# Expert (MoE) phase of the gated Flamingo kernel: deeper tile ring, a new stage order shared by the engines, and moved expert-index loads

A Trainium2 kernel in raw Bass, reviewed for correctness before it was run.

## The reference

~~~python
import numpy as np
import jax
import jax.numpy as jnp
def _softmax(x, axis=-1):
    return jax.nn.softmax(x, axis=axis)
def _gelu(x):
    return jax.nn.gelu(x, approximate=True)
def _silu(x):
    return jax.nn.silu(x)
def _sigmoid(x):
    return jax.nn.sigmoid(x)
def _layernorm(x, axis=-1, eps=1e-05):
    m = jnp.mean(x, axis=axis, keepdims=True)
    v = jnp.var(x, axis=axis, keepdims=True)
    return (x - m) / jnp.sqrt(v + eps)
def _scatter_add(tgt, idx, src, axis=0):
    return tgt.at[idx].add(src)
def _segment_sum(src, seg, n):
    return jax.ops.segment_sum(src, seg, n)
kernel_name = 'mk_flamingo_gated_d2_seqx_r4_d945dc'
def setup_inputs(seed: int=0):
    np.random.seed(seed)
    _w = jnp.asarray
    def _rec_inputs():
        import jax
        import jax.numpy as jnp
        _rk = jax.random.key(seed)
        x = 7.22e-05 + 1 * jax.random.normal(jax.random.fold_in(_rk, 1), (32, 256, 256), jnp.float32)
        _lenS = 256 - jax.random.randint(jax.random.fold_in(_rk, 7), (32,), 0, max(1, 256 // 4) + 1, jnp.int32)
        _lenS2 = 77 - jax.random.randint(jax.random.fold_in(_rk, 8), (32,), 0, max(1, 77 // 4) + 1, jnp.int32)
        _ctx_1024P = jax.random.normal(jax.random.fold_in(_rk, 11), (32, 16, 256), jnp.float32)
        _ctx_1024c = jax.random.dirichlet(jax.random.fold_in(_rk, 511), 0.3 * jnp.ones((16,), jnp.float32), (32, 77))
        _ctx_1024t = jnp.einsum('bsk,bkd->bsd', _ctx_1024c, _ctx_1024P)
        _ctx_1024t = _ctx_1024t * jax.lax.rsqrt(jnp.mean(jnp.square(_ctx_1024t)) + 1e-12) * 0.953939
        ctx_1024 = 4.14335e-05 + 0.999786 * (_ctx_1024t + 0.3 * jax.random.normal(jax.random.fold_in(_rk, 611), (32, 77, 256), jnp.float32))
        _g = jax.random.normal(jax.random.fold_in(_rk, 9001), (2, 2), jnp.float32)
        _g = jnp.sign(_g) * jnp.maximum(jnp.abs(_g), 1.0) + (_g == 0) * 1.0
        g_xattn = _g[0]
        g_ffn = _g[1]
        return (x, ctx_1024, g_xattn, g_ffn)
    x, ctx_1024, g_xattn, g_ffn = _rec_inputs()
    def _L0_xattn_setup():
        import jax, jax.numpy as jnp
        import numpy as np
        N_EMBD = 256
        N_HEAD = 16
        key = jax.random.key(seed)
        ks = jax.random.split(key, 8)
        C = N_EMBD
        s = 1.0 / np.sqrt(C)
        return {'x': jax.random.normal(ks[0], (8, 256, C), jnp.float32), 'encoder_output': jax.random.normal(ks[1], (8, 144, C), jnp.float32), 'Wq': jax.random.normal(ks[2], (C, C), jnp.float32) * s, 'bq': jnp.zeros((C,), jnp.float32), 'Wkv': jax.random.normal(ks[3], (2 * C, C), jnp.float32) * s, 'bkv': jnp.zeros((2 * C,), jnp.float32), 'Wo': jax.random.normal(ks[4], (C, C), jnp.float32) * s, 'bo': jnp.zeros((C,), jnp.float32)}
    _L0_xattn_all = _L0_xattn_setup()
    _L0_xattn_in = {k: v for k, v in _L0_xattn_all.items() if k in ('Wq', 'bq', 'Wkv', 'bkv', 'Wo', 'bo')}
    del _L0_xattn_all
    def _L0_ffn_setup():
        import jax, jax.numpy as jnp
        import numpy as np
        B, N, D = (4, 512, 256)
        SPARSITY = 0.01
        key = jax.random.key(seed)
        k1, k2, k3 = jax.random.split(key, 3)
        x = jax.random.normal(k1, (B, N, D), dtype=jnp.float32)
        spatial = jax.random.normal(k2, (D, D), dtype=jnp.float32) * 0.02
        freq = jnp.fft.fft(spatial, axis=-1)
        k = int(D * SPARSITY)
        mag = jnp.abs(freq)
        kth = jax.lax.top_k(mag, k)[0][:, -1:]
        w_sparse = jnp.where(mag >= kth, freq, 0.0 + 0j)
        bias = jax.random.normal(k3, (D,), dtype=jnp.float32) * 0.01
        return {'x': x, 'w_freq_real': jnp.real(w_sparse).astype(jnp.float32), 'w_freq_imag': jnp.imag(w_sparse).astype(jnp.float32), 'bias': bias}
    _L0_ffn_all = _L0_ffn_setup()
    _L0_ffn_in = {k: v for k, v in _L0_ffn_all.items() if k in ('w_freq_real', 'w_freq_imag', 'bias')}
    del _L0_ffn_all
    def _L1_xattn_setup():
        import math
        import jax, jax.numpy as jnp
        import numpy as np
        NUM_BUCKETS = 32
        MAX_DISTANCE = 128
        NUM_HEADS = 16
        def _relative_position_bucket_bidirectional(relative_position):
            nb = NUM_BUCKETS // 2
            buckets = (relative_position > 0).astype(jnp.int32) * nb
            rp = jnp.abs(relative_position)
            max_exact = nb // 2
            is_small = rp < max_exact
            rp_safe = jnp.maximum(rp, 1)
            large = max_exact + (jnp.log(rp_safe.astype(jnp.float32) / max_exact) / math.log(MAX_DISTANCE / max_exact) * (nb - max_exact)).astype(jnp.int32)
            large = jnp.minimum(large, nb - 1)
            return buckets + jnp.where(is_small, rp, large)
        def compute_bias(rel_bias, tgt_len, src_len):
            ctx = jnp.arange(tgt_len)[:, None]
            mem = jnp.arange(src_len)[None, :]
            buckets = _relative_position_bucket_bidirectional(mem - ctx)
            values = rel_bias[buckets]
            return jnp.transpose(values, (2, 0, 1))[None]
        key = jax.random.key(seed)
        ks = jax.random.split(key, 7)
        B, S, D = (4, 512, 256)
        s = 1.0 / math.sqrt(D)
        return {'query_states': jax.random.normal(ks[0], (B, S, D), jnp.float32), 'key_value_states': jax.random.normal(ks[1], (B, S, D), jnp.float32), 'wq': jax.random.normal(ks[2], (D, D), jnp.float32) * s, 'wk': jax.random.normal(ks[3], (D, D), jnp.float32) * s, 'wv': jax.random.normal(ks[4], (D, D), jnp.float32) * s, 'wo': jax.random.normal(ks[5], (D, D), jnp.float32) * s, 'rel_bias': jax.random.normal(ks[6], (NUM_BUCKETS, NUM_HEADS), jnp.float32)}
    _L1_xattn_all = _L1_xattn_setup()
    _L1_xattn_in = {k: v for k, v in _L1_xattn_all.items() if k in ('wq', 'wk', 'wv', 'wo', 'rel_bias')}
    del _L1_xattn_all
    def _L1_ffn_setup():
        import jax, jax.numpy as jnp
        import numpy as np
        DIM = 256
        NUM_EXPERTS = 8
        TOP_K = 2
        HIDDEN = 4 * DIM // TOP_K
        BS, SLEN = (1, 512)
        def _moe(x, gate_w, w_up, w_down, expert_bias):
            bs, slen, dim = x.shape
            xf = x.reshape(-1, dim)
            scores = jax.nn.sigmoid(xf @ gate_w.T)
            biased = scores + expert_bias
            _, sel = jax.lax.top_k(biased, TOP_K)
            top_scores = jnp.take_along_axis(scores, sel, axis=-1)
            def body(acc, ew):
                e, wu, wd = ew
                w_t = jnp.sum(jnp.where(sel == e, top_scores, 0.0), axis=-1)
                xe = xf * w_t[:, None]
                h = jnp.square(jax.nn.relu(xe @ wu.T))
                return (acc + h @ wd.T, None)
            out0 = jnp.zeros_like(xf)
            out, _ = jax.lax.scan(body, out0, (jnp.arange(NUM_EXPERTS), w_up, w_down))
            return out.reshape(bs, slen, dim)
        key = jax.random.key(seed)
        k0, k1, k2, k3 = jax.random.split(key, 4)
        x = jax.random.normal(k0, (BS, SLEN, DIM), dtype=jnp.float32)
        gate_w = jax.random.normal(k1, (NUM_EXPERTS, DIM), dtype=jnp.float32) * 0.02
        w_up = jax.random.normal(k2, (NUM_EXPERTS, HIDDEN, DIM), dtype=jnp.float32) * 0.02
        w_down = jax.random.normal(k3, (NUM_EXPERTS, DIM, HIDDEN), dtype=jnp.float32) * 0.02
        expert_bias = jnp.zeros((NUM_EXPERTS,), dtype=jnp.float32)
        return {'x': x, 'gate_w': gate_w, 'w_up': w_up, 'w_down': w_down, 'expert_bias': expert_bias}
    _L1_ffn_all = _L1_ffn_setup()
    _L1_ffn_in = {k: v for k, v in _L1_ffn_all.items() if k in ('gate_w', 'w_up', 'w_down', 'expert_bias')}
    del _L1_ffn_all
    return {'x': x, 'ctx_1024': ctx_1024, 'g_xattn': g_xattn, 'g_ffn': g_ffn, 'L0_xattn_Wq': _L0_xattn_in['Wq'], 'L0_xattn_bq': _L0_xattn_in['bq'], 'L0_xattn_Wkv': _L0_xattn_in['Wkv'], 'L0_xattn_bkv': _L0_xattn_in['bkv'], 'L0_xattn_Wo': _L0_xattn_in['Wo'], 'L0_xattn_bo': _L0_xattn_in['bo'], 'L0_ffn_w_freq_real': _L0_ffn_in['w_freq_real'], 'L0_ffn_w_freq_imag': _L0_ffn_in['w_freq_imag'], 'L0_ffn_bias': _L0_ffn_in['bias'], 'L1_xattn_wq': _L1_xattn_in['wq'], 'L1_xattn_wk': _L1_xattn_in['wk'], 'L1_xattn_wv': _L1_xattn_in['wv'], 'L1_xattn_wo': _L1_xattn_in['wo'], 'L1_xattn_rel_bias': _L1_xattn_in['rel_bias'], 'L1_ffn_gate_w': _L1_ffn_in['gate_w'], 'L1_ffn_w_up': _L1_ffn_in['w_up'], 'L1_ffn_w_down': _L1_ffn_in['w_down'], 'L1_ffn_expert_bias': _L1_ffn_in['expert_bias']}
def reference(x, ctx_1024, g_xattn, g_ffn, L0_xattn_Wq, L0_xattn_bq, L0_xattn_Wkv, L0_xattn_bkv, L0_xattn_Wo, L0_xattn_bo, L0_ffn_w_freq_real, L0_ffn_w_freq_imag, L0_ffn_bias, L1_xattn_wq, L1_xattn_wk, L1_xattn_wv, L1_xattn_wo, L1_xattn_rel_bias, L1_ffn_gate_w, L1_ffn_w_up, L1_ffn_w_down, L1_ffn_expert_bias):
    import jax
    import jax.numpy as jnp
    def _L0_xattn_ref(x, encoder_output, Wq, bq, Wkv, bkv, Wo, bo):
        import jax, jax.numpy as jnp
        import numpy as np
        N_EMBD = 256
        N_HEAD = 16
        B, T, C = x.shape
        I = encoder_output.shape[1]
        H, D = (N_HEAD, C // N_HEAD)
        q = jnp.einsum('btc,oc->bto', x, Wq) + bq
        kv = jnp.einsum('bic,oc->bio', encoder_output, Wkv) + bkv
        k, v = (kv[..., :C], kv[..., C:])
        q = q.reshape(B, T, H, D).transpose(0, 2, 1, 3)
        k = k.reshape(B, I, H, D).transpose(0, 2, 1, 3)
        v = v.reshape(B, I, H, D).transpose(0, 2, 1, 3)
        att = jnp.einsum('bhtd,bhid->bhti', q, k) * (1.0 / np.sqrt(D))
        att = jax.nn.softmax(att, axis=-1)
        y = jnp.einsum('bhti,bhid->bhtd', att, v)
        y = y.transpose(0, 2, 1, 3).reshape(B, T, C)
        return jnp.einsum('btc,oc->bto', y, Wo) + bo
    def _L0_ffn_ref(x, w_freq_real, w_freq_imag, bias):
        import jax, jax.numpy as jnp
        import numpy as np
        B, N, D = (4, 512, 256)
        SPARSITY = 0.01
        w = jax.lax.complex(w_freq_real, w_freq_imag)
        x_freq = jnp.fft.fft(x, axis=-1)
        y_freq = jnp.einsum('bnd,do->bno', x_freq, w)
        y = jnp.real(jnp.fft.ifft(y_freq, axis=-1))
        return y + bias
    def _L1_xattn_ref(query_states, key_value_states, wq, wk, wv, wo, rel_bias):
        import math
        import jax, jax.numpy as jnp
        import numpy as np
        NUM_BUCKETS = 32
        MAX_DISTANCE = 128
        NUM_HEADS = 16
        def _relative_position_bucket_bidirectional(relative_position):
            nb = NUM_BUCKETS // 2
            buckets = (relative_position > 0).astype(jnp.int32) * nb
            rp = jnp.abs(relative_position)
            max_exact = nb // 2
            is_small = rp < max_exact
            rp_safe = jnp.maximum(rp, 1)
            large = max_exact + (jnp.log(rp_safe.astype(jnp.float32) / max_exact) / math.log(MAX_DISTANCE / max_exact) * (nb - max_exact)).astype(jnp.int32)
            large = jnp.minimum(large, nb - 1)
            return buckets + jnp.where(is_small, rp, large)
        def compute_bias(rel_bias, tgt_len, src_len):
            ctx = jnp.arange(tgt_len)[:, None]
            mem = jnp.arange(src_len)[None, :]
            buckets = _relative_position_bucket_bidirectional(mem - ctx)
            values = rel_bias[buckets]
            return jnp.transpose(values, (2, 0, 1))[None]
        B, T, D = query_states.shape
        S = key_value_states.shape[1]
        H = NUM_HEADS
        dh = D // H
        def shape(x, L):
            return jnp.transpose(x.reshape(B, L, H, dh), (0, 2, 1, 3))
        q = shape(query_states @ wq, T)
        k = shape(key_value_states @ wk, S)
        v = shape(key_value_states @ wv, S)
        bias = compute_bias(rel_bias, T, S)
        scores = jnp.einsum('bhtd,bhsd->bhts', q, k) + bias
        weights = jax.nn.softmax(scores, axis=-1)
        attn = jnp.einsum('bhts,bhsd->bhtd', weights, v)
        attn = jnp.transpose(attn, (0, 2, 1, 3)).reshape(B, T, D)
        return attn @ wo
    def _L1_ffn_ref(x, gate_w, w_up, w_down, expert_bias):
        import jax, jax.numpy as jnp
        import numpy as np
        DIM = 256
        NUM_EXPERTS = 8
        TOP_K = 2
        HIDDEN = 4 * DIM // TOP_K
        BS, SLEN = (1, 512)
        def _moe(x, gate_w, w_up, w_down, expert_bias):
            bs, slen, dim = x.shape
            xf = x.reshape(-1, dim)
            scores = jax.nn.sigmoid(xf @ gate_w.T)
            biased = scores + expert_bias
            _, sel = jax.lax.top_k(biased, TOP_K)
            top_scores = jnp.take_along_axis(scores, sel, axis=-1)
            def body(acc, ew):
                e, wu, wd = ew
                w_t = jnp.sum(jnp.where(sel == e, top_scores, 0.0), axis=-1)
                xe = xf * w_t[:, None]
                h = jnp.square(jax.nn.relu(xe @ wu.T))
                return (acc + h @ wd.T, None)
            out0 = jnp.zeros_like(xf)
            out, _ = jax.lax.scan(body, out0, (jnp.arange(NUM_EXPERTS), w_up, w_down))
            return out.reshape(bs, slen, dim)
        return _moe(x, gate_w, w_up, w_down, expert_bias)
    x = x + jnp.tanh(g_xattn[0]) * _L0_xattn_ref(_layernorm(x, axis=-1), ctx_1024, L0_xattn_Wq, L0_xattn_bq, L0_xattn_Wkv, L0_xattn_bkv, L0_xattn_Wo, L0_xattn_bo)
    x = x + jnp.tanh(g_ffn[0]) * _L0_ffn_ref(_layernorm(x, axis=-1), L0_ffn_w_freq_real, L0_ffn_w_freq_imag, L0_ffn_bias)
    x = x + jnp.tanh(g_xattn[1]) * _L1_xattn_ref(_layernorm(x, axis=-1), ctx_1024, L1_xattn_wq, L1_xattn_wk, L1_xattn_wv, L1_xattn_wo, L1_xattn_rel_bias)
    x = x + jnp.tanh(g_ffn[1]) * _L1_ffn_ref(_layernorm(x, axis=-1), L1_ffn_gate_w, L1_ffn_w_up, L1_ffn_w_down, L1_ffn_expert_bias)
    return x
_drawn_inputs = setup_inputs
def setup_inputs(seed=0):
    import zlib
    import numpy as np
    out = dict(_drawn_inputs(seed))
    spreads = {'g_ffn': (-1.0, 0.6),
     'L0_xattn_bq': (0.0, 0.411),
     'L0_xattn_bkv': (0.0, 0.1),
     'L0_xattn_bo': (0.0, 0.1),
     'L1_ffn_expert_bias': (0.0, 0.629)}
    factors = {'L0_ffn_bias': 7.749, 'L1_ffn_gate_w': 5.239, 'L1_ffn_w_up': 4.305, 'L1_ffn_w_down': 3.957}
    for name, (base, spread) in spreads.items():
        noise = np.random.default_rng([zlib.crc32(name.encode()), seed]).standard_normal(out[name].shape)
        drawn = base * np.exp(spread * noise) if base else spread * noise
        out[name] = jnp.asarray(drawn.astype(out[name].dtype))
    for name, factor in factors.items():
        out[name] = (out[name] * factor).astype(out[name].dtype)
    return out
~~~

## The kernel before

This version passed the check below.

Parts that the change does not touch are left out, as marked.

~~~python
import math
from contextlib import ExitStack, contextmanager
import numpy as np
import concourse.bass as bass
from concourse import mybir
F32, F32R, BF16 = mybir.dt.float32, mybir.dt.float32r, mybir.dt.bfloat16
U32, I32 = mybir.dt.uint32, mybir.dt.int32
ALU, ACT, AX = mybir.AluOpType, mybir.ActivationFunctionType, mybir.AxisListType
P = 128
B, T, D = 32, 256, 256
S = 77
H, DH = 16, 16
G, HG = 2, 8
NC, NK = T // P, D // P
S0, S1 = 64, S - 64
NJ = HG // 2
MAIN, REST = HG * S0, HG * S1
KEYS = MAIN + REST
VW = DH + 1
GV = HG * VW
E, HID = 8, 512
NH = HID // P
TOK = B * T
PAIRS = B // 2
CAP = TOK + P
IDLE = E * CAP
NT = 2 * TOK // P + E
DEEP = 4
ROW = D + 1
EPS = 1e-5
LINE = T + S - 1
TURNS = ("t0", "a0", "t1", "t2", "a1", "t3")
def buckets(distance):
    nb, most = 16, 128
    rp = np.abs(distance)
    exact = nb // 2
    ratio = np.log(np.maximum(rp, 1).astype(np.float32) / np.float32(exact))
    large = exact + (ratio / np.float32(math.log(most / exact)) * np.float32(nb - exact)).astype(np.int32)
    return (distance > 0) * nb + np.where(rp < exact, rp, np.minimum(large, nb - 1))
def constants():
    p = np.arange(P)
    ident = np.eye(P)
    head_of_dim = p[:, None] // DH == np.arange(HG)
    head_of_rest = p[:, None] // S1 == np.arange(HG)
    expand = np.zeros((HG, KEYS))
    for h in range(HG):
        expand[h, h * S0:(h + 1) * S0] = 1
        expand[h, MAIN + h * S1:MAIN + (h + 1) * S1] = 1
    before = p[:, None] < p[None, :]
    k = np.arange(LINE)
    hot = np.zeros((32, LINE))
    hot[buckets(S - 1 - k), k] = 1
    a = 2 * np.pi * (np.outer(np.arange(D), np.arange(D)) % D) / D
    f = np.float32
    return {
        "c_ident": ident.astype(f), "c_head_of_dim": head_of_dim.astype(f), "c_head_of_rest": head_of_rest.astype(f),
        "c_expand": expand.astype(f), "c_before": before.astype(f), "c_hot": hot.astype(f),
        "c_cos": np.cos(a).astype(f), "c_sin": np.sin(a).astype(f),
    }
WQ0, WK0, WO0, WQ1, WK1, WO1, WF, WV0, WV1 = range(9)
WQ, WK, WO = (WQ0, WQ1), (WK0, WK1), (WO0, WO1)
def build(nc, a, out):
    acc = out
    sorted_rows = nc.dram_tensor("sorted_rows", [IDLE + P, ROW], F32, kind="Internal").ap()
    bias_line = nc.dram_tensor("bias_line", [H, LINE], F32, kind="Internal").ap()
    keep = ExitStack()
    part1 = ExitStack()
    part2 = ExitStack()
    def sbuf(ctx, name, shape, dt=F32):
        return ctx.enter_context(nc.sbuf_tensor(name, shape, dt))
    with keep:
        sems = {}
        def sem(name):
            if name not in sems:
                sems[name] = keep.enter_context(nc.semaphore(name))
            return sems[name]
        bank = [keep.enter_context(nc.psum_tensor(f"bank{i}", [P, 512], F32)) for i in range(5, 8)]
        sc = keep.enter_context(nc.psum_tensor("scores", [P, 5, 512], F32))
        bankA, bankB, bankC = bank
        ident = sbuf(keep, "ident", [P, P])
        run = sbuf(keep, "run", [P, E])
        token_id = sbuf(keep, "token_id", [P, NC])
        gates = sbuf(keep, "gates", [P, 4])
        first_row = sbuf(keep, "first_row", [P, E])
        tile_table = sbuf(keep, "tile_table", [1, 2 * NT], I32)
        sb1 = lambda name, shape, dt=F32: sbuf(part1, name, shape, dt)
        w_hi = sb1("w_hi", [P, 9, NK, D], F32R)
        w_lo = sb1("w_lo", [P, 9, NK, D], F32R)
        wg_hi = sb1("wg_hi", [P, NK, E], F32R)
        wg_lo = sb1("wg_lo", [P, NK, E], F32R)
        wg_raw = sb1("wg_raw", [P, NK, E])
        head_of_dim = sb1("head_of_dim", [P, HG])
        head_of_rest = sb1("head_of_rest", [P, HG])
        expand = sb1("expand", [HG, KEYS], F32R)
        ident_b = sb1("ident_b", [P, P], BF16)
        ident_r = sb1("ident_r", [P, P], F32R)
        before_b = sb1("before_b", [P, P], BF16)
        ones_b = sb1("ones_b", [P, P], BF16)
        iota_e = sb1("iota_e", [P, E])
        bq = sb1("bq", [P, G])
        bk = sb1("bk", [P, 2, G])
        bv_row = sb1("bv_row", [P, D])
        bo_row = sb1("bo_row", [P, D])
        ffn_row = sb1("ffn_row", [P, D])
        eb_row = sb1("eb_row", [P, E])
        table = sb1("table", [32, H])
        rows_each = sb1("rows_each", [P, NC])
        half_power = sb1("half_power", [P, NC])
        bias_hi = sb1("bias_hi", [P, G, NJ + 1, T], F32R)
        bias_lo = sb1("bias_lo", [P, G, NJ + 1, T], F32R)
        bias_t = sb1("bias_t", [P, NC, G, KEYS], BF16)
        x = [sb1(f"x{u}", [P, NC, D]) for u in range(2)]
        xn = [sb1(f"xn{u}", [P, NC, D]) for u in range(2)]
        x_end = sb1("x_end", [P, NC, D])
        xr = sb1("xr", [P, NC, D])
        stats = [sb1(f"stats{u}", [P, NC, 6]) for u in range(2)]
        mv = [sb1(f"mv{u}", [P, NC, 2]) for u in range(2)]
        var = [sb1(f"var{u}", [P, NC]) for u in range(2)]
        rstd = [sb1(f"rstd{u}", [P, NC]) for u in range(2)]
        t_hi = [sb1(f"t_hi{u}", [P, NK, T], F32R) for u in range(2)]
        t_lo = [sb1(f"t_lo{u}", [P, NK, T], F32R) for u in range(2)]
        q_hi = [sb1(f"q_hi{u}", [P, G, T], F32R) for u in range(2)]
        q_lo = [sb1(f"q_lo{u}", [P, G, T], F32R) for u in range(2)]
        ctx = [sb1(f"ctx{u}", [P, NK, S]) for u in range(2)]
        c_hi = sb1("c_hi", [P, NK, 2, 2 * S0 + REST], F32R)
        c_lo = sb1("c_lo", [P, NK, 2, 2 * S0 + REST], F32R)
        SP = S + 1
        k_hi = sb1("k_hi", [P, 2, G, 2, SP], F32R)
# ... lines 129 to 176 left out
        WEIGHTS = ((WQ0, "wq0_t"), (WK0, "wk0_t"), (WO0, "wo0_t"), (WV0, "wv0_t"),
# ... lines 178 to 191 left out
        SMALL = 16 * 16
        TABLES = 16 * (2 + HG + 4 * NC)
        LINKS = 52
        TOKEN_BANKS = ((0, 0), (0, 1), (G, 0), (1, 0), (1, 1))
# ... lines 196 to 222 left out
        def wait(engine, name, value):
            if not isinstance(value, int) or value > 0:
                engine.wait_ge(sem(name), value)
        def half(do, a, early, slots):
# ... lines 227 to 242 left out
            fill(3)
            if not early:
                do["queries_low"](*a, 1)
            do["turn_max"](*a, 0)
            fill(4)
            do["by_key"](*a, 0, range(0, 2))
            do["turn_max"](*a, 1)
            do["by_key"](*a, 0, range(2, NJ))
            do["exp"](*a, 0)
            fill(5)
            do["by_key"](*a, 1, range(NJ))
            fill(6)
            do["exp"](*a, 1)
            do["by_key"](*a, 2, ())
            do["exp"](*a, 2)
            fill(7)
            do["sums"](*a, 0, 0)
            do["sums"](*a, 0, 1)
            fill(8)
            do["sums"](*a, 1, 0)
            fill(9)
            do["sums"](*a, 1, 1)
            fill(10)
        def steps(*parts):
            return {n: [step for part in parts for step in part.get(n, ())] for n in range(1, 11)}
        def ffn_steps(u, t):
            return {1: [("turn", "a0", u, t, False)], 2: [("turn_low", "a0", u, t)], 3: [("output", 0, u, t)], 4: [("norm", 1, u, t)],
                    6: [("turn", "t1", u, t, False)], 7: [("turn_low", "t1", u, t), ("ffn", u, t)], 8: [("norm", 2, u, t)],
                    9: [("turn", "t2", u, t, False), ("turn_low", "t2", u, t)]}
        def router_steps(u, t, more):
            return {1: [("turn", "a1", u, t, False)], 2: [("turn_low", "a1", u, t)], 3: [("output", 1, u, t)], 4: [("norm", 3, u, t)],
                    6: [("turn", "t3", u, t, more)], 7: [("turn_low", "t3", u, t)], 8: [("gate", u, t), ("choose", u, t)]}
        def choose_steps(u, t):
            return {9: [("columns", u, t)], 10: [("places", u, t), ("weights", u, t)]}
        def send_steps(u, t):
            return {2: [("weigh", u, t)], 3: [("send", u, t)]}
        def start_steps(u, t):
            return {5: [("stats0", u, t)], 7: [("norm", 0, u, t)], 8: [("turn", "t0", u, t, False)], 9: [("turn_low", "t0", u, t)]}
        def spread_steps(l, u, t):
            return {4: [("spread", l, u, t, 0)], 6: [("spread", l, u, t, 1)], 8: [("spread", l, u, t, 2), ("spread", l, u, t, 3)]}
        def part1_order(do, fori):
            every = ("queries", "by_token", "join_max", "queries_low", "turn_max", "by_key", "exp", "sums", "turn", "turn_low", "output",
                     "norm", "ffn", "gate", "choose", "columns", "weights", "places", "stats0", "spread", "weigh", "send", "split_ctx", "keys", "values",
                     "values_rest", "keys_taken", "loads", "load_x", "store_x")
            do = {name: do.get(name, lambda *args: None) for name in every}
            def first_half(t, before, after):
                half(do, (0, t, 0), True, steps(before, {5: [("values", 1, t)], 7: [("values_rest", 1, t)]}, spread_steps(0, 1, t), start_steps(1, t), after))
            def second_half(t, before):
                half(do, (1, t, 0), True, steps(before, ffn_steps(0, t), spread_steps(1, 0, t)))
            def third_half(t, more):
                n = (t[0], t[1] + 1)
                half(do, (0, t, 1), False, steps(ffn_steps(1, t), spread_steps(1, 1, t), {
                    5: [("split_ctx", 0, n), ("split_ctx", 1, n)], 7: [("keys", 0, n)]} if more else {}))
            def fourth_half(t, more):
                n = (t[0], t[1] + 1)
                extra = (spread_steps(0, 0, n), {3: [("keys", 1, n)], 5: [("values", 0, n)], 7: [("values_rest", 0, n)]},
                         start_steps(0, n)) if more else ()
                if more:
                    do["keys_taken"](n)
                half(do, (1, t, 1), True, steps(router_steps(0, t, more), *extra, choose_steps(0, t)))
            start = (0, 0)
            do["loads"](start)
            for u in range(2):
                do["load_x"](u, start)
            for u in range(2):
                do["split_ctx"](u, start)
            for l in range(2):
                do["keys"](l, start)
            for n in range(4):
                do["spread"](0, 0, start, n)
            do["values"](0, start)
            do["values_rest"](0, start)
            do["stats0"](0, start)
            do["norm"](0, 0, start)
            do["turn"]("t0", 0, start, False)
            do["turn_low"]("t0", 0, start)
            first_half(start, {}, {})
            second_half(start, {})
            with fori(0, PAIRS - 1) as it:
                t, n = (it, 0), (it, 1)
                do["loads"](n)
                third_half(t, True)
                do["load_x"](0, n)
                do["store_x"](0, t)
                fourth_half(t, True)
                do["load_x"](1, n)
                do["store_x"](1, t)
                first_half(n, steps(send_steps(0, t), router_steps(1, t, False)), choose_steps(1, t))
                second_half(n, send_steps(1, t))
            t = (PAIRS - 1, 0)
            third_half(t, False)
            do["store_x"](0, t)
            fourth_half(t, False)
            do["store_x"](1, t)
            for slot in steps(send_steps(0, t), router_steps(1, t, False), choose_steps(1, t)).values():
                for stage, *args in slot:
                    do[stage](*args)
            for stage in ("weigh", "send"):
                do[stage](1, t)
        def in_order(fori, up, x_turn, down, h_turn):
            x_turn(0, 0)
            up(0, 0)
            x_turn(0, 1)
            h_turn(0, 0)
            up(0, 1)
            for j in range(1, DEEP):
                x_turn(0, j + 1)
                down(0, j - 1)
                h_turn(0, j)
                up(0, j + 1)
            with fori(0, NT // DEEP - 2) as k:
                for j in range(DEEP, 2 * DEEP):
                    x_turn(k, j + 1)
                    down(k, j - 1)
                    h_turn(k, j)
                    up(k, j + 1)
            k = NT // DEEP - 2
            for j in range(DEEP, 2 * DEEP):
                if j + 1 < 2 * DEEP:
                    x_turn(k, j + 1)
                down(k, j - 1)
                h_turn(k, j)
                if j + 1 < 2 * DEEP:
                    up(k, j + 1)
            down(k, 2 * DEEP - 1)
        block = keep.enter_context(nc.Block())
        @block.sync
        def _(sp):
            small = [
                (ident[:], a["c_ident"]), (head_of_dim[:], a["c_head_of_dim"]), (head_of_rest[:], a["c_head_of_rest"]),
                (before_f[:], a["c_before"]), (table[:], a["L1_xattn_rel_bias"]),
                (bq[:], a["L0_xattn_bq"].rearrange("(g p) -> p g", p=P)),
                (bk[:, 0, :], a["L0_xattn_bkv"][0:D].rearrange("(g p) -> p g", p=P)),
                (bv_row[:], a["L0_xattn_bkv"][D:2 * D].partition_broadcast(P)),
                (bo_row[:], a["L0_xattn_bo"].partition_broadcast(P)),
                (ffn_row[:], a["L0_ffn_bias"].partition_broadcast(P)),
                (eb_row[:], a["L1_ffn_expert_bias"].partition_broadcast(P)),
                (gates[:, 0:2], a["g_xattn"].partition_broadcast(P)),
                (gates[:, 2:4], a["g_ffn"].partition_broadcast(P)),
                (wg_raw[:], a["w_gate_t"].rearrange("(k p) n -> p k n", p=P)),
                (expand_raw, a["c_expand"]), (hot_raw, a["c_hot"]),
            ]
            with nc.allow_non_contiguous_dma(reason="two small biases"):
                for dst, src in small:
                    sp.dma_start(dst, src).then_inc(sem("small_in"), 16)
            sp.dma_start(fft_in[:, 0], a["c_cos"].rearrange("(k p) n -> p k n", p=P)).then_inc(sem("fft_in"), 16)
            sp.dma_start(fft_in[:, 1], a["c_sin"].rearrange("(k p) n -> p k n", p=P)).then_inc(sem("fft_in"), 16)
            sp.dma_start(fft_in[:, 2], a["L0_ffn_w_freq_real"].rearrange("(k p) n -> p k n", p=P)).then_inc(sem("fft_in"), 16)
            sp.dma_start(fft_in[:, 3], a["L0_ffn_w_freq_imag"].rearrange("(k p) n -> p k n", p=P)).then_inc(sem("fft_in"), 16)
            for w, name in WEIGHTS:
                sp.dma_start(w_raw[w], a[name].rearrange("(k p) n -> p k n", p=P)).then_inc(sem("w_in"), 16)
            sp.wait_ge(sem("line_ready"), 1)
            sp.dma_start(bias_line, line_sb).then_inc(sem("line_out"), 16)
            sp.wait_ge(sem("line_out"), 16)
            sp.wait_ge(sem("fft_done"), 1)
            sp.wait_ge(sem("w_split"), 2)
            line = bias_line.tensor
            for e in range(2):
                sp.dma_start(bias_f[e * S0:(e + 1) * S0],
                             bass.AP(line, e * LINE, [[1, S0], [2 * LINE, G * NJ], [1, T]])).then_inc(sem("tab_in"), 16)
            for hh in range(HG):
                sp.dma_start(bias_rest_f[hh * S1:(hh + 1) * S1],
                             bass.AP(line, hh * LINE + S0, [[1, S1], [HG * LINE, G], [1, T]])).then_inc(sem("tab_in"), 16)
            for c in range(NC):
                for g in range(G):
                    start = g * HG * LINE + c * P
                    sp.dma_start(bias_t_f[:, c, g], bass.AP(line, start, [[1, P], [LINE, HG], [1, S0]])).then_inc(sem("tab_in"), 16)
                    sp.dma_start(bias_t_rest_f[:, c, g], bass.AP(line, start + S0, [[1, P], [LINE, HG], [1, S1]])).then_inc(sem("tab_in"), 16)
            sp.wait_ge(sem("zero_ready"), 2)
            sp.dma_start(acc[TOK:TOK + P, :], zero_rows[:, 0:D]).then_inc(sem("acc_zero"), 16)
            sp.wait_ge(sem("setup_vec"), 1)
            sp.wait_ge(sem("setup_act"), 1)
            def loads(t):
                for u in range(2):
                    wait(sp, f"c_hi_ready{u}", num(t, 1, 0))
                    wait(sp, f"c_lo_ready{u}", num(t, 1, 0))
                    sp.dma_start(ctx[u][:], a["ctx_t"][bass.ds(num(t, 2, u), 1), :, :]
                                 .rearrange("b (k p) s -> p (b k) s", p=P)).then_inc(sem(f"ctx_in{u}"), 16)
            def load_x(u, t):
                wait(sp, f"x_added{u}", num(t, 3, 0))
                sp.dma_start(x[u][:], a["x_rows"][bass.ds(num(t, 2 * T, u * T), T), :]
                             .rearrange("(c p) d -> p c d", p=P)).then_inc(sem(f"x_in{u}"), 16)
            def store_x(u, t):
                sp.wait_ge(sem(f"x_added{u}"), num(t, 3, 3))
                sp.dma_start(acc[bass.ds(num(t, 2 * T, u * T), T), :].rearrange("(c p) d -> p c d", p=P), x_end[:])\
                  .then_inc(sem(f"x_out{u}"), 16)
            part1_order({"loads": loads, "load_x": load_x, "store_x": store_x}, sp.Fori)
            sp.wait_ge(sem("ranks_done1"), PAIRS)
            sp.wait_ge(sem("id_next"), 2 * PAIRS)
            sp.wait_ge(sem("place_ready1"), PAIRS)
            for u in range(2):
                sp.wait_ge(sem(f"routed_ready{u}"), PAIRS)
                sp.wait_ge(sem(f"x_out{u}"), PAIRS * 16)
                sp.wait_ge(sem(f"scattered{u}"), PAIRS * 64)
            sp.wait_ge(sem("table_ready"), 1)
            sp.wait_ge(sem("ended"), 16 * (E + 1))
            for n in range(2 * E):
                if n >= 4:
                    sp.wait_ge(sem("part_hi"), n - 3)
                    sp.wait_ge(sem("part_lo"), n - 3)
                name, k = (("w_up_t", NK), ("w_down_t", NH))[n % 2]
                sp.dma_start(raw[n % 4][:].rearrange("p (k n) -> p k n", k=k),
                             a[name][n // 2].rearrange("(k p) n -> p k n", p=P)).then_inc(sem(f"raw_in{n % 4}"), 16)
            def load(k, j):
                if j >= DEEP:
                    sp.wait_ge(sem("xe_used"), k * DEEP + (j - DEEP + 1))
                    sp.wait_ge(sem("ids_ready"), k * DEEP + (j - DEEP + 1))
                carrier(sp)
                row = sp.value_load(tile_table[0:1, bass.ds(k * DEEP + j, 1)], min_val=0, max_val=IDLE)
                sp.dma_start(xe[j % DEEP][:], sorted_rows[bass.ds(row, P), :]).then_inc(sem(f"xe_in{j % DEEP}"), 16)
            for j in range(DEEP):
                load(0, j)
            with sp.Fori(0, NT // DEEP - 1) as k:
                for j in range(DEEP):
                    load(k, DEEP + j)
        @block.gpsimd
        def _(pool):
            pool.memset(half_power[:], -0.5).then_inc(sem("consts"), 1)
            pool.memset(rows_each[:], float(T)).then_inc(sem("consts"), 1)
            pool.memset(bk[:, 1, :], 0.0).then_inc(sem("consts"), 1)
            pool.memset(ones_b[:], 1.0).then_inc(sem("consts"), 1)
            pool.iota(iota_e[:], pattern=[[1, E]], base=0, channel_multiplier=0,
                      allow_small_or_imprecise_dtypes=True).then_inc(sem("consts"), 1)
            pool.iota(first_row[:], pattern=[[CAP, E]], base=0, channel_multiplier=0,
# ... lines 467 to 523 left out
            def weights(u, t):
# ... lines 525 to 529 left out
                last.then_inc(sem(f"halved{u}"), 1)
                step = 1
                for width in (4, 2):
                    pool.wait_ge(sem(f"halved{u}"), num(t, 3, step))
                    pool.tensor_tensor(hot_s[:, :, :, 0:width], hot_s[:, :, :, 0:width], hot_s[:, :, :, width:2 * width], ALU.add)\
                        .then_inc(sem(f"halved{u}"), 1)
                    step += 1
                pool.wait_ge(sem(f"halved{u}"), num(t, 3, 3))
                pool.tensor_tensor(weight[u][:], hot_s[:, :, :, 0], hot_s[:, :, :, 1], ALU.add).then_inc(sem(f"weight_ready{u}"), 1)
# ... lines 539 to 669 left out
        def _(dve):
            links = [0]
            def link(ins, t=(0, 0)):
                links[0] += 1
                ins.then_inc(sem("dve_link"), 1)
                dve.wait_ge(sem("dve_link"), links[0] if isinstance(t[0], int) else t[0] * LINKS + links[0])
            dve.wait_ge(sem("fft_in"), 64)
            dve.tensor_scalar(fft_neg, fft_in[:, 3], -1.0, None, ALU.mult).then_inc(sem("fft_uv_out"), 1)
# ... lines 678 to 833 left out
            @contextmanager
            def loop(start, end):
                before = links[0]
                with dve.Fori(start, end) as it:
                    yield it
                    assert links[0] - before == LINKS, links[0] - before
                links[0] = before + (end - start) * LINKS
            part1_order({
                "keys": keys, "stats0": lambda u, t: stats_of(0, u, t), "norm": norm, "turn_low": turn_low,
# ... lines 843 to 898 left out
        def _(pe):
# ... lines 900 to 944 left out
            def turn(name, u, t, more):
# ... lines 946 to 949 left out
                if name[0] == "a":
                    pe.wait_ge(sem(f"attn_ready{u}"), num(t, 2 * NC, (int(name[1]) + 1) * NC))
                else:
                    pe.wait_ge(sem(f"xn_ready{u}"), num(t, 4, int(name[1]) + 1))
                rows = xr if name == "t3" else xn[u]
                for k in range(NK):
                    for c in range(NC):
                        last = pe.transpose(bankC[:, k * T + c * P:k * T + (c + 1) * P], rows[:, c, k * P:(k + 1) * P], ident[:])
                last.then_inc(sem(f"turned{u}"), 1)
            def turned(name, u, t):
                pe.wait_ge(sem(f"t_hi_ready{u}"), num(t, len(TURNS), TURNS.index(name) + 1))
                pe.wait_ge(sem(f"t_lo_ready{u}"), num(t, len(TURNS), TURNS.index(name) + 1))
            def rows_by(name, u, w, t):
                turned(name, u, t)
                for c in range(NC):
                    part = slice(c * P, (c + 1) * P)
                    last = product(bankB[:, c * D:(c + 1) * D],
                                   [(m[:, k, part], n[:, w, k]) for k in range(NK) for m, n in passes(t_hi[u], t_lo[u], w_hi, w_lo)])
                last.then_inc(sem(f"o_done{u}"), 1)
            def output(l, u, t):
                if (u, l) == (0, 0):
                    wait(pe, "place_ready1", num(t, 1, 0))
                if (u, l) == (1, 1):
                    pe.wait_ge(sem("place_ready0"), num(t, 1, 1))
                rows_by(f"a{l}", u, WO[l], t)
            def ffn(u, t):
                rows_by("t1", u, WF, t)
            def queries(u, t, l):
                turned(f"t{2 * l}", u, t)
                if l == 0:
                    pe.wait_ge(sem(f"v_ready{u}"), num(t, 2, 2))
                for g in range(G):
                    part = slice(g * P, (g + 1) * P)
                    last = product(bankA[:, g * T:(g + 1) * T],
                                   [(w[:, WQ[l], k, part], m[:, k]) for k in range(NK) for w, m in passes(w_hi, w_lo, t_hi[u], t_lo[u])])
                last.then_inc(sem(f"q_done{u}"), 1)
            def by_token(u, t, l, n):
                if n == 0:
                    pe.wait_ge(sem(f"kb_ready{l}{u}"), num(t, 4, 4))
                if n in (0, 2):
                    pe.wait_ge(sem(f"q_hi_ready{u}"), num(t, 2 * G, l * G + n // 2 + 1))
                if n < NC:
                    wait(pe, f"attn_ready{1 - u}", num(t, 2 * NC, (l + u) * NC + n + 1 - NC))
                for g, c in (TOKEN_BANKS[n],) if n != 2 else [(g, c) for c in range(NC) for g in range(G)]:
                    b = c * G + g
                    dst, cut = (sc[:, NC * g + c], slice(0, MAIN)) if n != 2 else (sc[:, 4, b * REST:(b + 1) * REST], slice(MAIN, KEYS))
                    pairs = [(q_hi[u][:, g, c * P:(c + 1) * P], kb_hi[:, l, u, g, cut])]
                    if l == 1:
                        pairs.append((ident_b[:], bias_t[:, c, g, cut]))
                    last = product(dst, pairs)
                last.then_inc(sem(f"m_done{u}"), 1)
            def turn_max(u, t, l, g):
                pe.wait_ge(sem(f"mx_ready{u}"), num(t, 2 * G, l * G + g + 1))
                for c in range(NC):
                    last = pe.transpose(sc[0:HG, G * g, c * P:(c + 1) * P], mx[u][:, c, g * HG:(g + 1) * HG], ident[:])
                last.then_inc(sem(f"mt_done{u}"), 1)
            def by_key(u, t, l, g, tiles):
                if g < G:
                    pe.wait_ge(sem(f"neg_mx_ready{u}"), num(t, 2 * G, l * G + g + 1))
                    pe.wait_ge(sem(f"q_lo_ready{u}"), num(t, 2 * G, l * G + g + 1))
                for gg, j in [(g, j) for j in tiles] if g < G else [(n, NJ) for n in range(G)]:
                    rows = P if j < NJ else REST
                    dst = sc[:, 2 * gg + j // 2, (j % 2) * T:(j % 2 + 1) * T] if j < NJ else sc[0:REST, 4, gg * T:(gg + 1) * T]
                    pairs = [(k_, q_[:, gg]) for k_, q_ in passes(cols(kb_hi, l, u, gg, j), cols(kb_lo, l, u, gg, j), q_hi[u], q_lo[u])]
                    pairs.append((expand[:, j * P:j * P + rows], neg_mx[u][:, gg]))
                    if l == 1:
                        pairs += [(ident_r[0:rows, 0:rows], b_[0:rows, gg, j]) for b_ in (bias_hi, bias_lo)]
                    last = product(dst, pairs)
                if g == G or tiles[-1] == NJ - 1:
                    last.then_inc(sem(f"sc_done{u}"), 1)
            def sums(u, t, l, c, g):
                if (c, g) == (0, 0):
                    pe.wait_ge(sem(f"exp_done{u}"), num(t, 2 * (G + 1), (l + 1) * (G + 1)))
                    pe.wait_ge(sem(f"v_ready{u}"), num(t, 2, 2))
                part = slice(c * P, (c + 1) * P)
                first = ((l * 2 + u) * G + g) * NJ * GV
                pairs = [(pr[u][:, g, j, part], vflat[:, first + j * GV:first + (j + 1) * GV]) for j in range(NJ)]
                pairs.append((pr_rest[u][:, g, part], vr[:, l, u, g].rearrange("p h v -> p (h v)")))
                last = product(sc[:, c, g * GV:(g + 1) * GV], pairs)
                if g == G - 1:
                    last.then_inc(sem(f"pvc_done{u}"), 1)
            def gate(u, t):
                turned("t3", u, t)
                for c in range(NC):
                    part = slice(c * P, (c + 1) * P)
                    last = product(bankB[:, c * E:(c + 1) * E],
                                   [(m[:, k, part], n[:, k]) for k in range(NK) for m, n in passes(t_hi[u], t_lo[u], wg_hi, wg_lo)])
                last.then_inc(sem(f"z_done{u}"), 1)
            def places(u, t):
                pe.wait_ge(sem(f"hot_ready{u}"), num(t, 1, 1))
                flat = hot_sum[:].rearrange("p c e -> p (c e)")
                pe.matmul(bankB[:, 0:NC * E], before_b[:], flat, start=True, stop=True)
                pe.matmul(bankB[:, NC * E:2 * NC * E], ones_b[:], flat, start=True, stop=True).then_inc(sem(f"ranks_done{u}"), 1)
            pe.wait_ge(sem("setup_vec"), 1)
            pe.wait_ge(sem("setup_act"), 1)
            pe.wait_ge(sem("w_split"), 3)
            part1_order({
                "keys": keys, "keys_taken": keys_taken, "values": values, "values_rest": values_rest, "turn": turn, "output": output, "ffn": ffn,
                "queries": queries, "by_token": by_token, "turn_max": turn_max, "by_key": by_key, "sums": sums, "gate": gate,
                "places": places,
            }, pe.Fori)
            pe.wait_ge(sem("part_hi"), 2 * E)
            pe.wait_ge(sem("part_lo"), 2 * E)
            def expert_of(k, j):
                return pe.value_load(tile_table[0:1, bass.ds(k * DEEP + (j + NT), 1)], min_val=0, max_val=E - 1)
            def x_turn(k, j):
                if j > 1:
                    experts["down", j - 2] = expert_of(k, j - 2)
                    experts["up", j] = expert_of(k, j)
                pe.wait_ge(sem(f"xe_in{j % DEEP}"), k * 16 + (j // DEEP + 1) * 16)
                for n in range(NK):
                    last = pe.transpose(sc[:, j % 2, n * P:(n + 1) * P], xe[j % DEEP][:, n * P:(n + 1) * P], ident[:])
                last.then_inc(sem("xe_used"), 1)
            experts = {}
            def up(k, j):
                e = experts.pop(("up", j)) if ("up", j) in experts else expert_of(k, j)
                pe.wait_ge(sem("xt_hi_ready"), k * DEEP + (j + 1))
                pe.wait_ge(sem("xt_lo_ready"), k * DEEP + (j + 1))
                product(sc[:, 2 + j % 2], [(m[:, n], w.rearrange("p e n -> p (e n)")[:, bass.ds(e * (NK * HID) + n * HID, HID)]) for n in range(NK)
                                           for m, w in passes(xt_hi[j % 2], xt_lo[j % 2], up_hi[:], up_lo[:])]).then_inc(sem("up_done"), 1)
            def h_turn(k, j):
                pe.wait_ge(sem("h_ready"), k * DEEP + (j + 1))
                for n in range(NH):
                    last = pe.transpose(bank_ht[j % 2][:, n * P:(n + 1) * P], h[j % 2][:, n * P:(n + 1) * P], ident[:])
                last.then_inc(sem("ht_done"), 1)
            def down(k, j):
                e = experts.pop(("down", j)) if ("down", j) in experts else expert_of(k, j)
                pe.wait_ge(sem("ht_hi_ready"), k * DEEP + (j + 1))
                pe.wait_ge(sem("ht_lo_ready"), k * DEEP + (j + 1))
                if j >= 2:
                    pe.wait_ge(sem("y_ready"), k * DEEP + (j - 1))
                product((bankA, bankB)[j % 2][:, 0:D], [(m[:, n], w.rearrange("p e n -> p (e n)")[:, bass.ds(e * (NH * D) + n * D, D)]) for n in range(NH)
                                                        for m, w in passes(ht_hi[j % 2], ht_lo[j % 2], down_hi[:], down_lo[:])]).then_inc(sem("down_done"), 1)
            in_order(pe.Fori, up, x_turn, down, h_turn)
        part2.close()
_CONSTANTS = constants()
def kernel(**inputs):
    import concourse.bacc as bacc
    from concourse.bass_utils import run_bass_kernel_spmd
    nc = bacc.Bacc("TRN2", target_bir_lowering=False, num_devices=1)
    arrays = {k: np.asarray(v) for k, v in inputs.items()}
    kv = arrays.pop("L0_xattn_Wkv")
    arrays["wq0_t"] = arrays.pop("L0_xattn_Wq").T
    arrays["wk0_t"] = kv[:D].T
    arrays["wv0_t"] = kv[D:].T
    arrays["wo0_t"] = arrays.pop("L0_xattn_Wo").T
    arrays["w_gate_t"] = arrays.pop("L1_ffn_gate_w").T
    arrays["w_up_t"] = arrays.pop("L1_ffn_w_up").transpose(0, 2, 1)
    arrays["w_down_t"] = arrays.pop("L1_ffn_w_down").transpose(0, 2, 1)
    arrays["ctx_t"] = arrays.pop("ctx_1024")[:, ::-1].transpose(0, 2, 1)
    arrays["x_rows"] = arrays.pop("x").reshape(TOK, D)
    arrays |= _CONSTANTS
    arrays = {k: np.ascontiguousarray(v) for k, v in arrays.items()}
    aps = {k: nc.dram_tensor(k, v.shape, mybir.dt.from_np(v.dtype), kind="ExternalInput").ap() for k, v in arrays.items()}
    out = nc.dram_tensor("out", [TOK + P, D], F32, kind="ExternalOutput").ap()
    build(nc, aps, out)
    result = run_bass_kernel_spmd(nc, [arrays], core_ids=[0]).results[0]["out"]
    return result[:TOK].reshape(B, T, D)
~~~

## The change

The change raises the ring of gathered row tiles from four to eight and rewrites `in_order` around one `step`. The up product of the next tile and the input transpose of the tile after it are issued before the hidden-state transpose and down product of older tiles, so the TensorEngine has independent work while other engines evacuate PSUM. The expert-index reads move with the stages: `x_turn` fetches the index for the coming `down`, and `h_turn` fetches the index for `up` two tiles ahead, so that no product waits for a register load.

~~~diff
--- before.py
+++ after.py
@@ -24,9 +24,9 @@
 PAIRS = B // 2
 CAP = TOK + P
 IDLE = E * CAP
 NT = 2 * TOK // P + E
-DEEP = 4
+DEEP = 8
 ROW = D + 1
 EPS = 1e-5
 LINE = T + S - 1
 TURNS = ("t0", "a0", "t1", "t2", "a1", "t3")
@@ -339,32 +339,27 @@
                     do[stage](*args)
             for stage in ("weigh", "send"):
                 do[stage](1, t)
         def in_order(fori, up, x_turn, down, h_turn):
+            def step(k, j, end=None):
+                if end is None or j + 1 < end:
+                    up(k, j + 1)
+                if end is None or j + 2 < end:
+                    x_turn(k, j + 2)
+                h_turn(k, j)
+                if j > 0:
+                    down(k, j - 1)
             x_turn(0, 0)
             up(0, 0)
             x_turn(0, 1)
-            h_turn(0, 0)
-            up(0, 1)
-            for j in range(1, DEEP):
-                x_turn(0, j + 1)
-                down(0, j - 1)
-                h_turn(0, j)
-                up(0, j + 1)
+            for j in range(DEEP):
+                step(0, j)
             with fori(0, NT // DEEP - 2) as k:
                 for j in range(DEEP, 2 * DEEP):
-                    x_turn(k, j + 1)
-                    down(k, j - 1)
-                    h_turn(k, j)
-                    up(k, j + 1)
+                    step(k, j)
             k = NT // DEEP - 2
             for j in range(DEEP, 2 * DEEP):
-                if j + 1 < 2 * DEEP:
-                    x_turn(k, j + 1)
-                down(k, j - 1)
-                h_turn(k, j)
-                if j + 1 < 2 * DEEP:
-                    up(k, j + 1)
+                step(k, j, 2 * DEEP)
             down(k, 2 * DEEP - 1)
         block = keep.enter_context(nc.Block())
         @block.sync
         def _(sp):
@@ -1052,11 +1047,10 @@
             pe.wait_ge(sem("part_lo"), 2 * E)
             def expert_of(k, j):
                 return pe.value_load(tile_table[0:1, bass.ds(k * DEEP + (j + NT), 1)], min_val=0, max_val=E - 1)
             def x_turn(k, j):
-                if j > 1:
-                    experts["down", j - 2] = expert_of(k, j - 2)
-                    experts["up", j] = expert_of(k, j)
+                if j > 2:
+                    experts["down", j - 3] = expert_of(k, j - 3)
                 pe.wait_ge(sem(f"xe_in{j % DEEP}"), k * 16 + (j // DEEP + 1) * 16)
                 for n in range(NK):
                     last = pe.transpose(sc[:, j % 2, n * P:(n + 1) * P], xe[j % DEEP][:, n * P:(n + 1) * P], ident[:])
                 last.then_inc(sem("xe_used"), 1)
@@ -1067,8 +1061,10 @@
                 pe.wait_ge(sem("xt_lo_ready"), k * DEEP + (j + 1))
                 product(sc[:, 2 + j % 2], [(m[:, n], w.rearrange("p e n -> p (e n)")[:, bass.ds(e * (NK * HID) + n * HID, HID)]) for n in range(NK)
                                            for m, w in passes(xt_hi[j % 2], xt_lo[j % 2], up_hi[:], up_lo[:])]).then_inc(sem("up_done"), 1)
             def h_turn(k, j):
+                if j + 2 < 2 * DEEP or not isinstance(k, int):
+                    experts["up", j + 2] = expert_of(k, j + 2)
                 pe.wait_ge(sem("h_ready"), k * DEEP + (j + 1))
                 for n in range(NH):
                     last = pe.transpose(bank_ht[j % 2][:, n * P:(n + 1) * P], h[j % 2][:, n * P:(n + 1) * P], ident[:])
                 last.then_inc(sem("ht_done"), 1)
~~~

## The check

The check is the build for the chip, then a run in the instruction-level simulator with its race detector on. The run must end, and the outputs must be finite and agree with the reference within bounds. The ways it can end:

A. it passes
B. a data race: two accesses to the same memory (SBUF, PSUM or DRAM) that nothing orders, a PSUM bank conflict among them
C. a semaphore race: a wait that different increments can meet, or an increment or clear that is not ordered with a wait and can change what the wait sees
D. deadlock or hang: instructions wait on each other for ever, whether the build finds the cycle, the simulator stops, or the run times out
E. NaN or inf turns up in an output or on the way
F. wrong values: finite, but they differ from the reference by more than the check allows
G. a read of memory that was never written or still holds another tile's data, or an access out of bounds
H. the build refuses the kernel: no space, an operand or instruction that the hardware rules do not allow, or a check of the builder such as low-precision accumulation
I. the chip stops the program with an error

## The review, before the run

**Trip counts.** `NT` is 2·8192/128 + 8 = 136, so `NT // DEEP` is 17.
- The prologue covers tiles 0–7. The loop runs k = 0..14 with j = 8..15, and the epilogue at k = 15 covers tiles 128–135.
- The loader fills 8 tiles and then runs 16 trips of 8. The totals agree.
- The largest j in `x_turn` is 17. There `xe_in1` is awaited at `k * 16 + 48`, the third fill of slot 1 counted from k, which is right.
- `expert_of(14, 17)` reads table entry 112 + 17 + 136 = 265 of 272, in bounds.

**PSUM reuse on PE.**
- `x_turn(j+2)` rewrites `sc[:, j % 2]` after `up(j)`, which waited for both splits of tile j. Safe.
- `up(j+1)` now precedes `h_turn(j)`. It rewrites the bank of `up(j-1)`, and `h_turn(j-1)` in the previous step waited `h_ready` for that tile. Safe.
- `h_turn(j)` rewrites `bank_ht[j % 2]` after `down(j-2)`, which waited `ht_hi_ready` and `ht_lo_ready`. Safe.
- `down(j)` still waits `y_ready` for tile j-2. Safe.

**SBUF reuse.**
- `load` waits `xe_used` and `ids_ready` for tile j - `DEEP`, and both scale with the new depth.
- The evacuating engines' stage bodies are not shown. If they also run through `in_order`, each two-slot buffer keeps just enough distance: `h` behind `h_turn(j-1)`, `ht` behind `down(j-2)`, `xt` behind `up(j)`. A hidden single buffer between the up product and `h` would be the risk.

**Deadlock.** `up(j+1)` needs splits whose transpose PE issued one step earlier. `h_turn(j)` needs `h` from an `up` issued one step earlier, and `down(j-1)` needs `ht` from the previous step. No wait points forward.

**Space.** Four more `xe` tiles cost about 4 KiB per partition. The four expert weight arrays, if they hold whole weights as the indexing suggests, take 128 KiB, so room should remain. Four more semaphores are a small addition.

**Expert indices, least trusted.** Before the change, each `step`-like group loaded `("down", j-2)` and `("up", j)` and popped both within the same group, so `experts` was empty at the loop's edge. Now `experts["up", j + 2] = expert_of(k, j + 2)` runs in `h_turn(k, j)`, and the entry is popped by `up` in the next step. That lifetime crosses the loop boundary.
- The last prologue step, `step(0, 7)`, leaves `("up", 9)` holding `expert_of(0, 9)`.
- Python traces the loop body once. Its first step calls `up(k, 9)`, and `experts.pop(("up", j)) if ("up", j) in experts` finds the prologue's entry. The emitted product reads a register loaded before the loop.
- The body's last `h_turn(k, 15)` loads `("up", 17)`, which is the tile that the next trip calls 9. Nothing copies it to the value that `up(k, 9)` reads, and no later code looks up key 17.
- Trip 0 is correct. Trips 1..14 use tile 9's expert for tiles 17, 25, …, 121.
- The epilogue's `up(15, 9)` finds no key 9 and loads afresh, so it is correct. `down` entries are popped in their own step and are also correct.

Rows are grouped by expert, and one expert can own at most 8192 rows, or 64 tiles. Many of those 14 tiles therefore belong to another expert: wrong `w_up`, right `w_down`. The index stays in 0..7, so every access is in bounds and finite. Each affected tile holds up to 128 rows with an expert output of order one, far above rounding. No semaphore or race check sees a stale register.

The one escape is the allocator giving the prologue value and the `("up", 17)` load the same physical register and keeping that load. Nothing in the code asks for it.

Chances: A 7%, B 4%, C 1%, D 3%, E 1%, F 79%, G 2%, H 2%, I 1%.

Forecast: F.

## The result

The version gave wrong values.

~~~text
output 0 (32, 256, 256): relative error 2.742e-01 (under 2e-2 is asked for); farthest at (31, 106, 134): -10.429095268249512 for 11.25566291809082
~~~

## The repair

A later version passed the same check. Against the failing version:

~~~diff
--- before.py
+++ after.py
@@ -1043,39 +1043,39 @@
                 "queries": queries, "by_token": by_token, "turn_max": turn_max, "by_key": by_key, "sums": sums, "gate": gate,
                 "places": places,
             }, pe.Fori)
             pe.wait_ge(sem("part_hi"), 2 * E)
             pe.wait_ge(sem("part_lo"), 2 * E)
             def expert_of(k, j):
                 return pe.value_load(tile_table[0:1, bass.ds(k * DEEP + (j + NT), 1)], min_val=0, max_val=E - 1)
             def x_turn(k, j):
                 if j > 2:
-                    experts["down", j - 3] = expert_of(k, j - 3)
+                    experts["down", id(k), j - 3] = expert_of(k, j - 3)
                 pe.wait_ge(sem(f"xe_in{j % DEEP}"), k * 16 + (j // DEEP + 1) * 16)
                 for n in range(NK):
                     last = pe.transpose(sc[:, j % 2, n * P:(n + 1) * P], xe[j % DEEP][:, n * P:(n + 1) * P], ident[:])
                 last.then_inc(sem("xe_used"), 1)
             experts = {}
             def up(k, j):
-                e = experts.pop(("up", j)) if ("up", j) in experts else expert_of(k, j)
+                e = experts.pop(("up", id(k), j)) if ("up", id(k), j) in experts else expert_of(k, j)
                 pe.wait_ge(sem("xt_hi_ready"), k * DEEP + (j + 1))
                 pe.wait_ge(sem("xt_lo_ready"), k * DEEP + (j + 1))
                 product(sc[:, 2 + j % 2], [(m[:, n], w.rearrange("p e n -> p (e n)")[:, bass.ds(e * (NK * HID) + n * HID, HID)]) for n in range(NK)
                                            for m, w in passes(xt_hi[j % 2], xt_lo[j % 2], up_hi[:], up_lo[:])]).then_inc(sem("up_done"), 1)
             def h_turn(k, j):
-                if j + 2 < 2 * DEEP or not isinstance(k, int):
-                    experts["up", j + 2] = expert_of(k, j + 2)
+                if j + 2 < 2 * DEEP:
+                    experts["up", id(k), j + 2] = expert_of(k, j + 2)
                 pe.wait_ge(sem("h_ready"), k * DEEP + (j + 1))
                 for n in range(NH):
                     last = pe.transpose(bank_ht[j % 2][:, n * P:(n + 1) * P], h[j % 2][:, n * P:(n + 1) * P], ident[:])
                 last.then_inc(sem("ht_done"), 1)
             def down(k, j):
-                e = experts.pop(("down", j)) if ("down", j) in experts else expert_of(k, j)
+                e = experts.pop(("down", id(k), j)) if ("down", id(k), j) in experts else expert_of(k, j)
                 pe.wait_ge(sem("ht_hi_ready"), k * DEEP + (j + 1))
                 pe.wait_ge(sem("ht_lo_ready"), k * DEEP + (j + 1))
                 if j >= 2:
                     pe.wait_ge(sem("y_ready"), k * DEEP + (j - 1))
                 product((bankA, bankB)[j % 2][:, 0:D], [(m[:, n], w.rearrange("p e n -> p (e n)")[:, bass.ds(e * (NH * D) + n * D, D)]) for n in range(NH)
                                                         for m, w in passes(ht_hi[j % 2], ht_lo[j % 2], down_hi[:], down_lo[:])]).then_inc(sem("down_done"), 1)
             in_order(pe.Fori, up, x_turn, down, h_turn)
         part2.close()
 _CONSTANTS = constants()
~~~

## Which parts matter

Each of these was run through the same check:

- only the part of the repair at lines 1052 to 1052 (from `experts["down", j - 3] = expert_of(k, j - 3)`) of the failing version: gave wrong values, as before
- only the part of the repair at lines 1059 to 1059 (from `e = experts.pop(("up", j)) if ("up", j) in experts else expert_of(k, j`) of the failing version: passed the check
- only the part of the repair at lines 1065 to 1066 (from `if j + 2 < 2 * DEEP or not isinstance(k, int):`) of the failing version: passed the check
- only the part of the repair at lines 1072 to 1072 (from `e = experts.pop(("down", j)) if ("down", j) in experts else expert_of(`) of the failing version: gave wrong values, as before

## Why

**The fault.** It lies in the lifetime of one entry of the Python dictionary `experts`, shared by two lines of the failing version:

- `h_turn` stores `experts["up", j + 2] = expert_of(k, j + 2)`.
- `up` reads `e = experts.pop(("up", j)) if ("up", j) in experts else expert_of(k, j)`.

The key names `j` but not the `k` for which the index was loaded. In `step`, `up(k, j + 1)` looks up the key for `j + 1` and `h_turn(k, j)` stores the one for `j + 2`, so an entry that is consumed is consumed one step after it is stored. The last step of the prologue and the last step of the loop body therefore each leave an entry behind; the epilogue does not, because there the condition on `j + 2` stops the store.

**Order of events, with `DEEP` = 8.**

1. The prologue runs `step(0, 0)` to `step(0, 7)`. In `step(0, 7)`, `h_turn(0, 7)` stores `("up", 9)`, loaded by `expert_of(0, 9)`.
2. The loop body is traced once with j = 8 to 15. Its first call is `up(k, 9)`. The key `("up", 9)` is present, so no load is emitted inside the loop, and the product uses the value loaded before it.
3. Within the body, j = 10 to 16 are stored and popped in pairs. `h_turn(k, 15)` stores `("up", 17)`, which no later code looks up.
4. On trip k, `up(k, 9)` serves tile 8k + 9. Trip 0 is tile 9, for which the value is right. Trips 1 to 14 are tiles 17, 25, …, 121, which multiply by the `w_up` slice that the old value names.
5. The epilogue has k = 15. `up(15, 9)` finds no key and loads afresh.

A stale tile whose own expert differs gets the wrong up product followed by the right down product. The result is finite and the relative error is 2.742e-01.

The earlier version called `x_turn(k, j + 1)`, `down(k, j - 1)` and `up(k, j + 1)` in one group, so both entries were stored and popped within it.

**The repair.** Adding `id(k)` to the up keys means that the prologue's entry, stored with k = 0, cannot match a lookup made with the loop variable. `up(k, 9)` then emits its own load on every trip. This cures the fault, because the index is read in the trip that uses it.

The partial runs confirm the place. Changing only line 1059, or only lines 1065 to 1066, passed. In either case the stored and looked-up keys no longer agree, so every `up` falls back to `expert_of(k, j)` and the early loads go unused. The full repair keeps the early load for most tiles.

The `down` changes, at line 1052 alone or line 1072 alone, still gave wrong values. Each `down` entry was already stored and popped within one step, so these lines play no part. By the code, dropping `or not isinstance(k, int)` is not needed either: it only removes the loop's early loads for j + 2 = 16 and 17. With that condition alone and the old keys, `h_turn(0, 7)` would still store `("up", 9)`, since 9 < 16, and the fault would remain (not run).

**Not settled.** The evidence does not show how many of the 14 tiles belonged to another expert. It does not show whether the register behind the old value kept tile 9's index through every trip, or which tile holds the farthest element.

## On a chip

By the code, a chip would compute wrong products too: the emitted program picks the weight slice by a value loaded before the loop, and the repair that passed changes no wait. By the code nothing there would raise an error. This rests on the kernel's code; no chip run is shown.

## The review in hindsight

The review forecast F and named the cause. The deciding step was following the `experts` dictionary across the loop edge: "The last prologue step, `step(0, 7)`, leaves `("up", 9)` holding `expert_of(0, 9)`", followed by the remark that the body is traced once, so the lookup in `up(k, 9)` finds that entry. It also cleared the `down` entries, and the partial runs agree: changing only a `down` line left the values wrong, while changing either side of the `up` key passed.

The weak point is the size estimate, "an expert output of order one", which was not worked out from the weight scales. The tool's farthest element is -10.429 for 11.256, a difference of about 21.7; that is the extreme over the output and does not show the typical size. The conclusion held all the same: the relative error of 2.742e-01 is well above the 2e-2 asked for. The open question about register allocation was stated as an escape; the failing run shows that it did not rescue the version.

## What to carry to other kernels

When a kernel builder caches loaded registers in a Python dictionary, list what is left in it at every loop boundary. A body traced once will consume a leftover whose key it looks up and use it on every trip. Whenever a load is moved one stage earlier, check that the store and the use still fall in the same traced trip, and that a key stored in one loop region cannot match a lookup in another, for instance by naming the loop variable in the key. Waits and buffer reuse can all be right while the index is stale, and here only the comparison of values reported it.
